# A change to a kernel

A Trainium2 kernel in Tile for eight cores. Each change is traced through the code before it is run; then its result is given, and at the end why.

## The inputs

From the reference program:

~~~python
kernel_name = 'mk_adaln_attn_ffn_d1_seqx_r8_fb44ea'
~~~

The reference program's inputs, by name, type and shape, before any split over the cores:

~~~text
x: bfloat16 [64, 32, 512]
cond_128: bfloat16 [64, 128]
fside_S_0: bfloat16 [32]
L0_cond_W0: bfloat16 [128, 128]
L0_cond_b0: bfloat16 [128]
L0_cond_W1: bfloat16 [128, 128]
L0_cond_b1: bfloat16 [128]
L0_cond_W2: bfloat16 [128, 8]
L0_cond_b2: bfloat16 [8]
L0_cond_weight: bfloat16 [8, 32, 32, 1]
L0_cond_bias_k: bfloat16 [8, 32]
L0_attn_Wq: bfloat16 [512, 512]
L0_attn_Wkv: bfloat16 [512, 32]
L0_attn_Wo: bfloat16 [512, 512]
L0_cond2_weight: bfloat16 [32, 8, 9]
L0_cond2_c_weight: bfloat16 [32, 128]
L0_ffn_W_org: bfloat16 [512, 512]
L0_ffn_lora_down: bfloat16 [8, 512, 64]
L0_ffn_lora_up: bfloat16 [8, 64, 512]
L0_ffn_lora_keys: bfloat16 [8, 128]
L0_ffn_Wq: bfloat16 [128, 512]
~~~

## The kernel

This version passes the check below.

~~~python
import ml_dtypes
import numpy as np
import concourse.bass as bass
from concourse import mybir
from concourse.libnrt import PhysicalAddress, logical_to_physical_core_id
from concourse.replica_groups import get_dma_mask_from_physical
BF = mybir.dt.bfloat16
FP = mybir.dt.float32
HF = mybir.dt.float16
ACTF = mybir.ActivationFunctionType
ALU = mybir.AluOpType
AX = mybir.AxisListType
ET = mybir.EngineType
def input_shard_spec():
    return {
        "x": (("core_a", "core_b", "hbm"), None, None),
        "cond_128": (("core_a", "core_b", "hbm"), None),
    }
def _const_tables():
    p = np.arange(128)
    a = np.zeros((128, 270), np.float32)
    a[:, 0:128] = np.eye(128)
    a[:, 128:132] = (p[:, None] // 32) == np.arange(4)[None, :]
    a[:, 132:136] = 0.25 * (((p[:, None] // 16) % 4) == np.arange(4)[None, :])
    a[:, 136:140] = ((p[:, None] % 32) // 8) == np.arange(4)[None, :]
    a[:, 140:142] = ((p[:, None] // 32) % 2) == np.arange(2)[None, :]
    a[:, 142:270] = (p[:, None] % 32) == (p[None, :] % 32)
    sel = np.zeros((8, 256), np.float32)
    for t in range(2):
        sel[:, 128 * t:128 + 128 * t] = np.arange(8)[:, None] == (4 * t + p[None, :] // 32)
    slopes = np.array([(2.0 ** (-0.25)) ** (i + 1) for i in range(32)], np.float32)
    q = np.arange(32)
    rel = (q[None, :] - q[:, None]).astype(np.float32)
    bias = slopes[None, :, None] * rel[:, None, :]
    bias = np.where((q[None, :] <= q[:, None])[:, None, :], bias, -1e30)
    hi = bias.astype(ml_dtypes.bfloat16)
    lo = np.where(bias > -1e29, bias - hi.astype(np.float32), 0.0)
    b = np.zeros((128, 512), np.float32)
    for j in range(2):
        hs = [8 * n + 4 * j + i for n in (0, 2, 1, 3) for i in range(4)]
        b[64 * j:64 * j + 32] = hi.astype(np.float32)[:, hs].reshape(32, 512)
        b[64 * j + 32:64 * j + 64] = lo[:, hs].reshape(32, 512)
    def split3(z):
        r = []
        for _ in range(3):
            w = z.astype(ml_dtypes.bfloat16).astype(np.float32)
            r.append(w)
            z = z - w
        return np.stack(r)
    c = np.zeros((70, 1152), np.float32)
    for gq in range(8):
        h = 8 * (0, 2, 1, 3)[gq % 4] + 4 * (gq // 4) + p // 32
        k = p % 32
        sl = slice(128 * gq, 128 * gq + 128)
        c[0:16, sl] = np.arange(16)[:, None] == (4 * (gq % 4) + p // 32)[None, :]
        c[32:64, sl] = q[:, None] == k[None, :]
        c[64:67, sl] = split3((slopes[h] * k).astype(np.float32))
        c[67:70, sl] = split3(-slopes[h])
    c[32:64, 1024:] = np.where(q[:, None] > (p % 32)[None, :], -1e30, 0.0)
    c[64:67, 1024:] = 1.0
    c[67:70, 1024:] = (p % 32)[None, :]
    return tuple(z.astype(ml_dtypes.bfloat16) for z in (a, b, sel, c))
def kernel(tc, ins, outs):
    nc = tc.nc
    v, s, g, t_, y_ = nc.vector, nc.scalar, nc.gpsimd, nc.tensor, nc.sync
    out = outs[0]
    ta, tb, ts, tl = _const_tables()
    ca_d = nc.inline_tensor(ta, name="const_a")
    cs_d = nc.inline_tensor(ts, name="const_s")
    cb_d = nc.inline_tensor(tb, name="const_b")
    cl_d = nc.inline_tensor(tl, name="const_l")
    with (
        tc.tile_pool(name="sb", bufs=1) as sb,
        tc.tile_pool(name="psum", bufs=1, space=bass.MemoryType.PSUM) as pp,
    ):
        def sbt(name, shape, dt=BF):
            return sb.tile(shape, dt, name=name, tag=name)
        def ps(t, shape=(128, 512), dt=FP):
            return pp.tile(list(shape), dt, name=f"w{t}", tag=f"w{t}", bufs=2)
        def ps2(t):
            return pp.tile([128, 1024], FP, name=f"S{t}", tag=f"S{t}", bufs=1)
        def bc(ap, dim, n):
            a = ap.unsqueeze(dim)
            sh = list(a.shape)
            sh[dim] = n
            return a.broadcast_to(sh)
        recv = [sbt("recv0", [128, 8, 512])] + [sbt(f"recv1{k}", [128, 8, 256]) for k in range(2)]
        osb = [sbt("osb0", [128, 512])] + [sbt(f"osb1{k}", [128, 256]) for k in range(2)]
        condT, cond = sbt("condT", [128, 8]), sbt("cond", [8, 128])
        W0, W1b, W2b = sbt("W0", [128, 128]), sbt("W1b", [128, 128]), sbt("W2b", [128, 8])
        W2 = sbt("W2", [128, 8], FP)
        b0, b1, b2 = sbt("b0", [1, 128]), sbt("b1", [1, 128]), sbt("b2", [1, 8])
        ca, cb, csel = sbt("ca", [128, 270]), sbt("cb", [128, 512]), sbt("csel", [8, 256])
        cl = sbt("cl", [70, 1152])
        p32, p32c = sbt("p32", [32, 8, 33]), sbt("p32c", [32, 201])
        x = [sbt(f"x{t}", [128, 512]) for t in range(2)]
        Wq, Wkv, Wo = sbt("Wq", [128, 4, 512]), sbt("Wkv", [128, 4, 32]), sbt("Wo", [128, 4, 512])
        Worg, down, up = sbt("Worg", [128, 4, 512]), sbt("down", [128, 8, 4, 64]), sbt("up", [128, 4, 512])
        Wqf, keys = sbt("Wqf", [128, 512]), sbt("keys", [8, 128])
        ones = sbt("ones", [128, 128])
        xp = [sbt(f"xp{t}", [128, 520]) for t in range(2)]
        ysr = [sbt(f"ysr{t}", [128, 4, 4, 32]) for t in range(2)]
        xr = ins["x"].rearrange("(t b) s h -> t (b s) h", t=2)
        dum = sbt("dum", [128, 1], FP)
        v.memset(dum[:], 0.0)
        v.memset(ones[:], 1.0)
        s.activation(dum[:], dum[:], ACTF.Gelu)
        y_.dma_start(out=condT[:], in_=ins["cond_128"].rearrange("b d -> d b"))
        y_.dma_start(out=W0[:], in_=ins["L0_cond_W0"][:, :])
        y_.dma_start(out=b0[:], in_=ins["L0_cond_b0"][:].unsqueeze(0))
        y_.dma_start(out=W1b[:], in_=ins["L0_cond_W1"][:, :])
        y_.dma_start(out=b1[:], in_=ins["L0_cond_b1"][:].unsqueeze(0))
        y_.dma_start(out=p32[:, :, 0:32], in_=ins["L0_cond_weight"].rearrange("k o i one -> o k (i one)"))
        y_.dma_start(out=ca[:], in_=ca_d[:, :])
        y_.dma_start(out=x[0][:], in_=xr[0])
        y_.dma_start(out=Wkv[:], in_=ins["L0_attn_Wkv"].rearrange("(c p) n -> p c n", p=128))
        y_.dma_start(out=x[1][:], in_=xr[1])
        y_.dma_start(out=cb[:], in_=cb_d[:, :])
        y_.dma_start(out=Wq[:], in_=ins["L0_attn_Wq"].rearrange("(c p) n -> p c n", p=128))
        y_.dma_start(out=cl[:], in_=cl_d[:, :])
        wor = ins["L0_attn_Wo"].rearrange("(n m e) o -> n e m o", n=2, m=4)
        for n in range(2):
            y_.dma_start(out=Wo[64 * n:64 * n + 64], in_=wor[n])
        y_.dma_start(out=Worg[:], in_=ins["L0_ffn_W_org"].rearrange("(c p) n -> p c n", p=128))
        y_.dma_start(out=down[:].rearrange("p e c r -> p e (c r)"),
                     in_=ins["L0_ffn_lora_down"].rearrange("e (p c) r -> p e (c r)", c=4))
        y_.dma_start(out=Wqf[:], in_=ins["L0_ffn_Wq"][:, :])
        y_.dma_start(out=up[:], in_=ins["L0_ffn_lora_up"].rearrange("(ch e) r o -> (e r) ch o", e=2))
        g.dma_start(out=W2b[:], in_=ins["L0_cond_W2"][:, :])
        g.dma_start(out=p32[:, :, 32], in_=ins["L0_cond_bias_k"].rearrange("k o -> o k"))
        g.dma_start(out=b2[:], in_=ins["L0_cond_b2"][:].unsqueeze(0))
        g.dma_start(out=csel[:], in_=cs_d[:, :])
        g.dma_start(out=p32c[:, 0:72], in_=ins["L0_cond2_weight"].rearrange("o i t -> o (i t)"))
        g.dma_start(out=p32c[:, 72:200], in_=ins["L0_cond2_c_weight"][:, :])
        g.dma_start(out=p32c[:, 200:201], in_=ins["fside_S_0"][:].unsqueeze(1))
        g.dma_start(out=cond[:], in_=ins["cond_128"][:, :])
        ident = ca[:, 0:128]
        m4, m8, mg, m2 = ca[:, 128:132], ca[:, 132:136], ca[:, 136:140], ca[:, 140:142]
        ind = ca[:, 142:270]
        with (
            tc.collective(replica_groups=[list(range(8))], shared_outs=[r[:] for r in recv], sems=3) as cc,
            tc.manual_schedule(engines={ET.PE, ET.Activation, ET.DVE, ET.Pool}),
        ):
            warm = ps2(1)
            def spin(n):
                for _ in range(n):
                    t_.matmul(warm[:, 0:128], lhsT=ones[:], rhs=ones[:], start=True, stop=True)
            spin(20)
            p1 = ps(0)
            t_.matmul(p1[:, 0:8], lhsT=W0[:], rhs=condT[:], start=True, stop=False)
            t_.matmul(p1[:, 0:8], lhsT=b0[:], rhs=ones[0:1, 0:8], start=False, stop=True)
            h1, h1h, h1l = sbt("h1", [128, 8], FP), sbt("h1h", [128, 8]), sbt("h1l", [128, 8])
            s.activation(h1h[:], p1[:, 0:8], ACTF.Gelu)
            s.activation(h1[:], p1[:, 0:8], ACTF.Gelu)
            v.tensor_tensor(h1l[:], h1[:], h1h[:], ALU.subtract)
            spin(5)
            p2 = ps(1)
            t_.matmul(p2[:, 0:8], lhsT=b1[:], rhs=ones[0:1, 0:8], start=True, stop=False)
            t_.matmul(p2[:, 0:8], lhsT=W1b[:], rhs=h1h[:], start=False, stop=False)
            t_.matmul(p2[:, 0:8], lhsT=W1b[:], rhs=h1l[:], start=False, stop=True)
            h2 = sbt("h2", [128, 8], FP)
            s.activation(h2[:], p2[:, 0:8], ACTF.Gelu)
            s.activation(dum[:], p2[:, 0:1], ACTF.Exp, scale=0.0)
            v.tensor_copy(W2[:], W2b[:])
            spin(3)
            p3 = ps(0)
            t_.matmul(p3[0:8, 0:8], lhsT=h2[:], rhs=W2[:], start=True, stop=False)
            t_.matmul(p3[0:8, 0:8], lhsT=ones[0:1, 0:8], rhs=b2[:], start=False, stop=True)
            prep = ps(1)
            t_.matmul(prep[:, 0:264], lhsT=ind[0:32], rhs=p32[:].rearrange("p k i -> p (k i)"), start=True, stop=True)
            spin(5)
            lm = sbt("lm", [8, 1], FP)
            v.tensor_reduce(lm[:], p3[0:8, 0:8], AX.X, ALU.max, negate=True)
            att16, ls, lr16 = sbt("att16", [8, 8], HF), sbt("ls", [8, 1], FP), sbt("lr16", [8, 1], HF)
            s.activation(att16[:], p3[0:8, 0:8], ACTF.Exp, bias=lm[:], accum_out=ls[:])
            prm = sbt("prm", [128, 8, 33])
            v.tensor_copy(prm[:].rearrange("p k i -> p (k i)"), prep[:, 0:264])
            with nc.allow_low_precision("softmax denominators in fp16, like the weights they scale"):
                v.reciprocal(lr16[:], ls[:])
            patt = ps(0)
            for t in range(2):
                t_.matmul(patt[:, 8 * t:8 * t + 8], lhsT=csel[:, 128 * t:128 * t + 128], rhs=att16[:],
                          start=True, stop=True)
            for t in range(2):
                t_.matmul(patt[:, 16 + t:17 + t], lhsT=csel[:, 128 * t:128 * t + 128], rhs=lr16[:],
                          start=True, stop=True)
            spin(14)
            aggT, dagb = [], []
            attc = sbt("attc", [128, 18], FP)
            lrs = attc[:, 16:18]
            m4r = sbt("m4r", [128, 2, 4], FP)
            for t in range(2):
                tmp = sbt(f"aggtmp{t}", [128, 8, 33], FP)
                if t == 0:
                    v.tensor_tensor(tmp[:], prm[:], bc(patt[:, 0:8], 2, 33), ALU.mult)
                    v.tensor_copy(attc[:], patt[:, 0:18])
                else:
                    g.tensor_tensor(tmp[:], prm[:], bc(attc[:, 8:16], 2, 33), ALU.mult)
                agg = sbt(f"agg{t}", [128, 33], FP)
                v.tensor_reduce(agg[:], tmp[:].rearrange("p k i -> p i k"), AX.X, ALU.add)
                if t == 0:
                    v.tensor_tensor(m4r[:], bc(m4, 1, 2), bc(lrs, 2, 4), ALU.mult)
                agt = sbt(f"agt{t}", [128, 32], FP)
                v.transpose(agt[:], agg[:, 0:32])
                ags = sbt(f"ags{t}", [128, 1], FP)
                v.tensor_tensor(ags[:], agg[:, 32:33], lrs[:, t:t + 1], ALU.mult)
                ab = sbt(f"aggT{t}", [128, 4, 32], HF)
                v.tensor_tensor(ab[:], bc(agt[:], 1, 4), bc(m4r[:, t, :], 2, 32), ALU.mult)
                aggT.append(ab)
                db = sbt(f"dagb{t}", [128, 128], HF)
                s.activation(db[:], ident, ACTF.Copy, scale=ags[:])
                dagb.append(db)
            WkR = sbt("WkR", [128, 4, 128])
            for c in range(4):
                g.tensor_copy(WkR[:, c, :].rearrange("p (h d) -> p h d", h=8), bc(Wkv[:, c, 0:16], 1, 8))
            Rm = [[sbt(f"Rm{t}{j}", [70, 128]) for j in range(2)] for t in range(2)]
            Vb = [sbt(f"Vb{t}", [128, 4, 68]) for t in range(2)]
            for t in range(2):
                g.tensor_copy(Vb[t][:, :, 64:68], bc(m4, 1, 4))
                g.memset(xp[t][:, 0:4], 0.0)
                g.memset(xp[t][:, 516:520], 0.0)
            g.dma_start(out=keys[:], in_=ins["L0_ffn_lora_keys"][:, :])
            for t in range(2):
                g.memset(ysr[t][:], 0.0)
            for t in range(2):
                for j in range(2):
                    g.tensor_copy(Rm[t][j][:], cl[:, 1024:1152])
            S = [None, None]
            st = [dict(), dict()]
            def stage_sb(t):
                sp = ps2(t)
                for hf in range(2):
                    t_.matmul(sp[:, hf * 512:(hf + 1) * 512], lhsT=ind[64 * hf:64 * hf + 64],
                              rhs=cb[64 * hf:64 * hf + 64], start=True, stop=True, skip_group_check=True)
                S[t] = sp
            def stage_a(t):
                pcT = ps(t)
                for c in range(4):
                    cs_ = slice(c * 128, (c + 1) * 128)
                    t_.matmul(pcT[:, cs_], lhsT=x[t][:, cs_], rhs=aggT[t][:].rearrange("p b o -> p (b o)"),
                              start=(c == 0), stop=True, skip_group_check=True)
                t_.matmul(pcT[:].rearrange("p (c n) -> p c n", c=4), lhsT=ones[:], rhs=bc(dagb[t][:], 1, 4),
                          start=False, stop=True, skip_group_check=True)
                cT = sbt(f"cT{t}", [128, 4, 128], HF)
                s.copy(cT[:, 0:2].rearrange("p c n -> p (c n)"), pcT[:, 0:256])
                if t == 0:
                    s.copy(cT[:, 2:4].rearrange("p c n -> p (c n)"), pcT[:, 256:512])
                else:
                    v.tensor_copy(cT[:, 2:4].rearrange("p c n -> p (c n)"), pcT[:, 256:512])
                st[t]["cT"] = cT
            def stage_kv(t):
                cT = st[t]["cT"]
                pkv = ps(t)
                for c in range(4):
                    t_.matmul(pkv[:, 0:128], lhsT=WkR[:, c, :], rhs=cT[:, c, :],
                              start=(c == 0), stop=(c == 3))
                for c in range(4):
                    t_.matmul(pkv[:, 128:144], lhsT=cT[:, c, :], rhs=Wkv[:, c, 16:32], start=(c == 0), stop=(c == 3))
                Kb = sbt(f"Kb{t}", [128, 4, 4, 32], HF)
                v.tensor_tensor(Kb[:], bc(pkv[:, 0:128].rearrange("p (b k) -> p b k", b=4), 2, 4),
                                bc(bc(m8, 1, 4), 3, 32), ALU.mult)
                Ve = sbt(f"Ve{t}", [128, 4, 16], HF)
                Vp = sbt(f"Vp{t}", [128, 16], HF)
                s.copy(Vp[:], pkv[:, 128:144])
                g.tensor_tensor(Ve[:], bc(Vp[:], 1, 4), bc(m4, 2, 16), ALU.mult)
                st[t].update(Ve=Ve, Kb=Kb)
            def stage_q(t, j):
                cT = st[t]["cT"]
                if j == 0:
                    st[t].update(pq=ps(t), qT=sbt(f"qT{t}", [128, 4, 128], HF))
                pq, qT = st[t]["pq"], st[t]["qT"]
                for i in (2 * j, 2 * j + 1):
                    n = (0, 2, 1, 3)[i]
                    for c in range(4):
                        t_.matmul(pq[:, i * 128:(i + 1) * 128], lhsT=Wq[:, c, n * 128:(n + 1) * 128],
                                  rhs=cT[:, c, :], start=(c == 0), stop=(c == 3))
                s.copy(qT[:, 2 * j:2 * j + 2].rearrange("p c n -> p (c n)"), pq[:, 256 * j:256 * j + 256])
            def stage_v(t):
                pv = ps(t)
                t_.matmul(pv[:, 0:64], lhsT=ind, rhs=st[t]["Ve"][:].rearrange("p b d -> p (b d)"), start=True, stop=True)
                Vr = sbt(f"Vr{t}", [128, 4, 16], HF)
                s.copy(Vr[:].rearrange("p b d -> p (b d)"), pv[:, 0:64])
                g.tensor_tensor(Vb[t][:, :, 0:64].rearrange("p b (h d) -> p b h d", h=4), bc(Vr[:], 2, 4),
                                bc(bc(m4, 1, 4), 3, 16), ALU.mult)
            def stage_s(t):
                qT, Kb = st[t]["qT"], st[t]["Kb"]
                for n in range(4):
                    for hf in range(2):
                        for b in range(4):
                            o = hf * 512 + n * 128
                            t_.matmul(S[t][32 * b:32 * b + 32, o:o + 128],
                                      lhsT=qT[64 * hf:64 * hf + 64, n, 32 * b:32 * b + 32],
                                      rhs=Kb[64 * hf:64 * hf + 64, b].rearrange("p h k -> p (h k)"),
                                      start=False, stop=True, skip_group_check=True)
            def stage_stq(t):
                qT, Kb = st[t]["qT"], st[t]["Kb"]
                ST = [ps(t), ps(t)]
                for b in range(4):
                    for j in range(2):
                        t_.matmul(ST[j][:].rearrange("p (n q) -> p n q", n=4)[:, :, 32 * b:32 * b + 32],
                                  lhsT=Kb[64 * j:64 * j + 64, b].rearrange("p h k -> p (h k)"),
                                  rhs=qT[64 * j:64 * j + 64, :, 32 * b:32 * b + 32],
                                  start=(b == 0), stop=True, skip_group_check=True)
                st[t]["ST"] = ST
                st[t]["AT"] = [sbt(f"AT{t}{j}", [128, 4, 128]) for j in range(2)]
            def stage_max(t, j):
                mx = sbt(f"mx{t}{j}", [128, 16])
                s3 = S[t][:].rearrange("p (h k) -> p h k", h=32)
                with nc.allow_low_precision("row max rounded to bf16"):
                    v.tensor_reduce(mx[:], s3[:, 16 * j:16 * j + 16], AX.X, ALU.max, negate=True)
                st[t][f"mx{j}"] = mx
            def stage_mt(t, j):
                mx = st[t][f"mx{j}"]
                pm = S[t][:, 512 * j:512 * j + 64].bitcast(BF)
                t_.transpose(pm[0:16, 0:128], mx[:], ident)
                s.copy(Rm[t][j][0:16, :], pm[0:16, 0:128])
            def stage_ep(t, j):
                ST = st[t]["ST"][j]
                for k in range(4):
                    gq = 4 * j + k
                    t_.matmul(ST[:, 128 * k:128 * k + 128], lhsT=cl[:, 128 * gq:128 * gq + 128], rhs=Rm[t][j][:],
                              start=False, stop=True, skip_group_check=True)
            def stage_ea(t, j):
                s.activation(st[t]["AT"][j][:].rearrange("p g n -> p (g n)"), st[t]["ST"][j][:], ACTF.Exp)
            def stage_av(t, j):
                AT = st[t]["AT"][j]
                if j == 0:
                    st[t]["pO"] = ps2(t)
                    st[t]["oT"] = sbt(f"oT{t}", [128, 4, 128])
                pO = st[t]["pO"]
                for k in range(4):
                    for b in range(4):
                        t_.matmul(pO[32 * b:32 * b + 32, 512 * j + 68 * k:512 * j + 68 * k + 68],
                                  lhsT=AT[:, k, 32 * b:32 * b + 32], rhs=Vb[t][:, b, :],
                                  start=True, stop=True, skip_group_check=True)
            def stage_n(t, j):
                po = st[t]["pO"][:, 512 * j:512 * j + 272].rearrange("p (g n) -> p g n", g=4)
                rD = sbt(f"rD{t}{j}", [128, 4, 4], FP)
                v.reciprocal(rD[:], po[:, :, 64:68])
                on = sbt(f"on{t}{j}", [128, 256])
                v.tensor_tensor(on[:].rearrange("p (g h d) -> p g h d", g=4, h=4),
                                po[:, :, 0:64].rearrange("p g (h d) -> p g h d", h=4), bc(rD[:], 3, 16), ALU.mult)
                st[t][f"on{j}"] = on
            def stage_ot(t, j):
                on, oT = st[t][f"on{j}"], st[t]["oT"]
                pt = ps(t, (128, 1024), BF)
                for k in range(2):
                    t_.transpose(pt[:, 128 * k:128 * k + 128], on[:, 128 * k:128 * k + 128], ident)
                s.copy(oT[:, j::2], pt[:, 0:256].rearrange("p (c n) -> p c n", c=2))
            def stage_o(t):
                oT = st[t]["oT"]
                px = ps(t)
                for c in (0, 2, 1, 3):
                    t_.matmul(px[:], lhsT=oT[:, c, :], rhs=Wo[:, c, :], start=(c == 0), stop=(c == 3))
                v.tensor_tensor(xp[t][:, 4:516], px[:], x[t][:], ALU.add)
            def stage_conv(t):
                yT = sbt(f"yT{t}", [128, 4, 128])
                py = ps2(t)
                for c in range(4):
                    for tt in range(-1, 9):
                        for r in range(2):
                            rs = slice(64 * r, 64 * r + 64)
                            o = py[:, 512 * r + 66 * c:512 * r + 66 * c + 66]
                            if tt < 0:
                                t_.matmul(o, lhsT=ones[rs, :], rhs=dctx[t][rs, :], start=True, stop=False)
                            else:
                                t_.matmul(o, lhsT=xp[t][rs, c + tt:c + tt + 509:4], rhs=Wc[rs, tt, :],
                                          start=False, stop=(tt == 8))
                for r in range(2):
                    pv = py[:, 512 * r:512 * r + 264].rearrange("p (c n) -> p c n", c=4)
                    v.tensor_copy(ysr[t][:, :, 2 * r:2 * r + 2, 0], pv[:, :, 64:66])
                    s.copy(yT[:, :, 64 * r:64 * r + 64], pv[:, :, 0:64])
                st[t]["yT"] = yT
            def stage_pc(t):
                co = st[t]["co"]
                pC = ps(t)
                for c in range(4):
                    t_.matmul(pC[:, 4 * c:4 * c + 4], lhsT=co[:, 2 * c:2 * c + 2, :].rearrange("p e r -> p (e r)"),
                              rhs=ident[:, 0:128:32], start=True, stop=True)
                Cc = sbt(f"Cc{t}", [128, 16], FP)
                v.tensor_copy(Cc[:], pC[:, 0:16])
                st[t]["Cc"] = Cc
            def stage_router(t):
                pl = ps(t)
                for c in range(4):
                    t_.matmul(pl[:, 0:8], lhsT=ysr[t][:, c].rearrange("p b o -> p (b o)"), rhs=G[:, c, :],
                              start=(c == 0), stop=(c == 3))
                rm = sbt(f"rm{t}", [128, 1], FP)
                v.tensor_reduce(rm[:], pl[:, 0:8], AX.X, ALU.max, negate=True)
                re = sbt(f"re{t}", [128, 8], FP)
                rsum = sbt(f"rsum{t}", [128, 1], FP)
                s.activation(re[:], pl[:, 0:8], ACTF.Exp, bias=rm[:], accum_out=rsum[:])
                rr = sbt(f"rr{t}", [128, 1], FP)
                v.reciprocal(rr[:], rsum[:])
                co = sbt(f"co{t}", [128, 8, 64])
                v.tensor_scalar(co[:], bc(re[:], 2, 64), rr[:], None, ALU.mult)
                st[t]["co"] = co
            def stage_h(t):
                yT = st[t]["yT"]
                ph = ps(t)
                for n in range(4):
                    for c in range(4):
                        t_.matmul(ph[:, n * 128:(n + 1) * 128],
                                  lhsT=downc[:, c, n * 128:(n + 1) * 128], rhs=yT[:, c, :],
                                  start=(c == 0), stop=(c == 3))
                st[t]["ph"] = ph
            def stage_hs(t):
                ph, Cc = st[t]["ph"], st[t]["Cc"]
                hs = sbt(f"hs{t}", [128, 4, 128])
                v.tensor_tensor(hs[:].rearrange("p c (b n) -> p (c b) n", b=4),
                                ph[:].rearrange("p (cb n) -> p cb n", n=32), bc(Cc[:], 2, 32), ALU.mult)
                st[t]["hs"] = hs
            def stage_base(t):
                yT = st[t]["yT"]
                po = ps2(t)
                for c in range(4):
                    t_.matmul(po[:, 0:512], lhsT=yT[:, c, :], rhs=WoT[:, c, :], start=(c == 0), stop=(c == 3))
                st[t]["po"] = po
            def stage_out(t):
                po, hs = st[t]["po"], st[t]["hs"]
                pieces = [(0, 0, 512)] if t == 0 else [(1, 0, 256), (2, 256, 512)]
                for k, lo_, hi_ in pieces:
                    for c in range(4):
                        t_.matmul(po[:, lo_:hi_], lhsT=hs[:, c, :], rhs=up[:, c, lo_:hi_], start=False, stop=(c == 3),
                                  skip_group_check=True)
                    v.tensor_tensor(osb[k][:], po[:, lo_:hi_], xp[t][:, 4 + lo_:4 + hi_], ALU.add)
            def send(pieces, first):
                for arm in tc.SwitchCoreId([ET.Pool], n=128):
                    r = arm.logical % 8
                    root = logical_to_physical_core_id(arm.logical - r, arm.pa.node_id)
                    rpa = PhysicalAddress.from_phys(root)
                    for k in pieces:
                        if r != 0:
                            cc.remote_dma(recv[k][:, r], osb[k][:], pid=rpa.pnc, routing_id=rpa.rid,
                                          dma_engine_mask=get_dma_mask_from_physical(arm.pa.phys, root),
                                          remote_sem=cc.sems[k])
                        else:
                            if first and k == pieces[0]:
                                cc.wait_entry_barrier(synchronizes=[])
                            tot = sum(
                                bin(get_dma_mask_from_physical(
                                    logical_to_physical_core_id(arm.logical + q, arm.pa.node_id), arm.pa.phys)).count("1")
                                for q in range(1, 8))
                            cc.wait_inc(cc.sems[k], tot, acquire=[recv[k][:]])
            cj = [sbt(f"cj{t}", [128, 128], FP) for t in range(2)]
            prm2 = sbt("prm2", [128, 457])
            ETr, Wc = sbt("convET", [128, 9, 32]), sbt("Wc", [128, 9, 66])
            E = sbt("convE", [128, 9, 4, 8])
            wsum = sbt("wsum", [128, 9], FP)
            dctx = [sbt(f"dctx{t}", [128, 66]) for t in range(2)]
            cs = [sbt(f"cs{t}", [128, 1], FP) for t in range(2)]
            def prep_conv_a():
                pm = ps(1)
                t_.matmul(pm[:, 0:201], lhsT=ind[0:32], rhs=p32c[:], start=True, stop=True, skip_group_check=True)
                for t in range(2):
                    t_.matmul(pm[:, 201 + 128 * t:329 + 128 * t], lhsT=csel[:, 128 * t:128 * t + 128], rhs=cond[:],
                              start=True, stop=True)
                s.copy(prm2[:], pm[:, 0:457])
                wv = prm2[:, 0:72].rearrange("p (i t) -> p t i", i=8)
                g.tensor_tensor(E[:], bc(wv, 2, 4), bc(bc(mg, 1, 9), 3, 8), ALU.mult)
                for t in range(2):
                    g.tensor_tensor(cj[t][:], prm2[:, 201 + 128 * t:329 + 128 * t], prm2[:, 72:200], ALU.mult)
            def prep_conv_b():
                v.transpose(ETr[:].rearrange("p t o -> p (t o)"), E[:].rearrange("p t a b -> p (t a b)"))
                g.tensor_tensor(Wc[:, :, 0:64].rearrange("p t (b o) -> p t b o", b=2), bc(ETr[:], 2, 2),
                                bc(bc(m2, 1, 9), 3, 32), ALU.mult)
            def prep_conv_c():
                v.tensor_reduce(wsum[:], ETr[:], AX.X, ALU.add)
                g.tensor_tensor(Wc[:, :, 64:66], bc(wsum[:], 2, 2), bc(m2, 1, 9), ALU.mult)
            def prep_ctx(t):
                v.tensor_reduce(cs[t][:], cj[t][:], AX.X, ALU.add)
            def prep_dctx(t):
                g.tensor_tensor(cs[t][:], cs[t][:], prm2[:, 200:201], ALU.add)
                for r in range(2):
                    rs = slice(64 * r, 64 * r + 64)
                    g.tensor_scalar(dctx[t][rs, 0:64], ident[rs, rs], cs[t][rs], None, ALU.mult)
                g.tensor_scalar(dctx[t][:, 64:66], m2, cs[t][:], None, ALU.mult)
            G = sbt("G", [128, 4, 8])
            def prep_router(t):
                pk = ps(t)
                t_.matmul(pk[:, 0:8], lhsT=keys[:], rhs=ident[0:8, 0:8], start=True, stop=True)
                kT = sbt("kT", [128, 8])
                s.copy(kT[:], pk[:, 0:8])
                for c in range(4):
                    t_.matmul(pk[:, 64 + 8 * c:72 + 8 * c], lhsT=Wqf[:, c::4], rhs=kT[:], start=True, stop=True)
                s.activation(G[:].rearrange("p c e -> p (c e)"), pk[:, 64:96], ACTF.Copy,
                             scale=float(1.0 / (32.0 * np.sqrt(128.0))))
            WoT = sbt("WoT", [128, 4, 512])
            downc = sbt("downc", [128, 4, 512])
            def prep_wot(c):
                pw = ps(c % 2, (128, 1024), BF)
                for oc in range(4):
                    t_.transpose(pw[:, oc * 128:(oc + 1) * 128], Worg[:, oc, c::4], ident)
                s.copy(WoT[:, c, :], pw[:, 0:512])
            stage_a(0)
            stage_sb(0)
            stage_a(1)
            stage_kv(0)
            stage_q(0, 0)
            stage_q(0, 1)
            stage_kv(1)
            prep_conv_a()
            stage_q(1, 0)
            stage_s(0)
            stage_q(1, 1)
            stage_v(0)
            stage_stq(0)
            stage_max(0, 0)
            prep_conv_b()
            stage_max(0, 1)
            stage_sb(1)
            stage_v(1)
            stage_mt(0, 0)
            stage_s(1)
            stage_ep(0, 0)
            stage_mt(0, 1)
            stage_stq(1)
            stage_max(1, 0)
            stage_max(1, 1)
            stage_ea(0, 0)
            stage_ep(0, 1)
            stage_mt(1, 0)
            stage_ea(0, 1)
            stage_ep(1, 0)
            stage_av(0, 0)
            stage_mt(1, 1)
            stage_ea(1, 0)
            stage_ep(1, 1)
            stage_av(0, 1)
            for t in range(2):
                prep_ctx(t)
            prep_dctx(0)
            stage_n(0, 0)
            stage_ea(1, 1)
            stage_n(0, 1)
            stage_ot(0, 0)
            stage_av(1, 0)
            stage_n(1, 0)
            stage_ot(0, 1)
            stage_av(1, 1)
            stage_n(1, 1)
            prep_conv_c()
            stage_o(0)
            stage_ot(1, 0)
            stage_ot(1, 1)
            for c in range(4):
                g.tensor_copy(downc[:, c, :].rearrange("p (e r) -> p e r", e=8), down[:, :, c, :])
            prep_dctx(1)
            stage_o(1)
            prep_router(0)
            prep_wot(1)
            prep_wot(0)
            stage_conv(0)
            stage_router(0)
            prep_wot(3)
            prep_wot(2)
            stage_h(0)
            stage_pc(0)
            stage_base(0)
            stage_hs(0)
            stage_out(0)
            send([0], True)
            stage_conv(1)
            stage_router(1)
            stage_h(1)
            stage_pc(1)
            stage_base(1)
            stage_hs(1)
            stage_out(1)
            send([1, 2], False)
        o4 = out.rearrange("(r t b) s h -> t (b s) r h", r=8, t=2)
        for arm in tc.SwitchCoreId([ET.SP], n=128):
            if arm.logical % 8 == 0:
                for k, t, lo_, hi_ in ((0, 0, 0, 512), (1, 1, 0, 256), (2, 1, 256, 512)):
                    y_.dma_start(out=o4[t][:, 0, lo_:hi_], in_=osb[k][:])
                    y_.dma_start(out=o4[t][:, 1:8, lo_:hi_], in_=recv[k][:, 1:8])
~~~

## The check

Each version is built for the chip and then run in the instruction-level simulator with its race detector on. The run must end, and the outputs must be finite and agree with the reference within bounds. A version can fail by a data race, a semaphore race, a deadlock, NaN or inf, wrong values, a read of memory that it has not written, or a refusal by the build. The simulator fills memory that was never written with NaN and refuses most reads of bytes that still belong to an earlier tile. Tile gives a tile its slot at its first write; tiles of one tag take their slots in the order in which the code first writes them, while other ready work may be reordered; a deadlock over slots is found when the kernel is built.

## Change 1, to the kernel above

~~~diff
--- before.py
+++ after.py
@@ -84,8 +84,8 @@
             sh = list(a.shape)
             sh[dim] = n
             return a.broadcast_to(sh)
-        recv = [sbt("recv0", [128, 8, 512])] + [sbt(f"recv1{k}", [128, 8, 256]) for k in range(2)]
-        osb = [sbt("osb0", [128, 512])] + [sbt(f"osb1{k}", [128, 256]) for k in range(2)]
+        recv = [sbt(f"recv{k}", [128, 8, 256]) for k in range(4)]
+        osb = [sbt(f"osb{k}", [128, 256]) for k in range(4)]
         condT, cond = sbt("condT", [128, 8]), sbt("cond", [8, 128])
         W0, W1b, W2b = sbt("W0", [128, 128]), sbt("W1b", [128, 128]), sbt("W2b", [128, 8])
         W2 = sbt("W2", [128, 8], FP)
@@ -138,7 +138,7 @@
         m4, m8, mg, m2 = ca[:, 128:132], ca[:, 132:136], ca[:, 136:140], ca[:, 140:142]
         ind = ca[:, 142:270]
         with (
-            tc.collective(replica_groups=[list(range(8))], shared_outs=[r[:] for r in recv], sems=3) as cc,
+            tc.collective(replica_groups=[list(range(8))], shared_outs=[r[:] for r in recv], sems=4) as cc,
             tc.manual_schedule(engines={ET.PE, ET.Activation, ET.DVE, ET.Pool}),
         ):
             warm = ps2(1)
@@ -234,49 +234,50 @@
                               rhs=cb[64 * hf:64 * hf + 64], start=True, stop=True, skip_group_check=True)
                 S[t] = sp
             def stage_a(t):
-                pcT = ps(t)
-                for c in range(4):
-                    cs_ = slice(c * 128, (c + 1) * 128)
-                    t_.matmul(pcT[:, cs_], lhsT=x[t][:, cs_], rhs=aggT[t][:].rearrange("p b o -> p (b o)"),
-                              start=(c == 0), stop=True, skip_group_check=True)
-                t_.matmul(pcT[:].rearrange("p (c n) -> p c n", c=4), lhsT=ones[:], rhs=bc(dagb[t][:], 1, 4),
-                          start=False, stop=True, skip_group_check=True)
                 cT = sbt(f"cT{t}", [128, 4, 128], HF)
-                s.copy(cT[:, 0:2].rearrange("p c n -> p (c n)"), pcT[:, 0:256])
-                if t == 0:
-                    s.copy(cT[:, 2:4].rearrange("p c n -> p (c n)"), pcT[:, 256:512])
-                else:
-                    v.tensor_copy(cT[:, 2:4].rearrange("p c n -> p (c n)"), pcT[:, 256:512])
+                for j in range(2):
+                    pcT = ps(t)
+                    for k in range(2):
+                        c = 2 * j + k
+                        t_.matmul(pcT[:, 128 * k:128 * k + 128], lhsT=x[t][:, c * 128:(c + 1) * 128],
+                                  rhs=aggT[t][:].rearrange("p b o -> p (b o)"),
+                                  start=(k == 0), stop=True, skip_group_check=True)
+                    t_.matmul(pcT[:, 0:256].rearrange("p (c n) -> p c n", c=2), lhsT=ones[:], rhs=bc(dagb[t][:], 1, 2),
+                              start=False, stop=True, skip_group_check=True)
+                    (s.copy, v.tensor_copy)[j](cT[:, 2 * j:2 * j + 2].rearrange("p c n -> p (c n)"), pcT[:, 0:256])
                 st[t]["cT"] = cT
+            pkvs = []
             def stage_kv(t):
                 cT = st[t]["cT"]
-                pkv = ps(t)
+                if t == 0:
+                    pkvs.append(ps2(1))
+                pkv = pkvs[0][:, 512 * t:512 * t + 512]
                 for c in range(4):
                     t_.matmul(pkv[:, 0:128], lhsT=WkR[:, c, :], rhs=cT[:, c, :],
                               start=(c == 0), stop=(c == 3))
                 for c in range(4):
                     t_.matmul(pkv[:, 128:144], lhsT=cT[:, c, :], rhs=Wkv[:, c, 16:32], start=(c == 0), stop=(c == 3))
                 Kb = sbt(f"Kb{t}", [128, 4, 4, 32], HF)
+                Vp = sbt(f"Vp{t}", [128, 16], HF)
+                Ve = sbt(f"Ve{t}", [128, 4, 16], HF)
                 v.tensor_tensor(Kb[:], bc(pkv[:, 0:128].rearrange("p (b k) -> p b k", b=4), 2, 4),
                                 bc(bc(m8, 1, 4), 3, 32), ALU.mult)
-                Ve = sbt(f"Ve{t}", [128, 4, 16], HF)
-                Vp = sbt(f"Vp{t}", [128, 16], HF)
-                s.copy(Vp[:], pkv[:, 128:144])
+                v.tensor_copy(Vp[:], pkv[:, 128:144])
                 g.tensor_tensor(Ve[:], bc(Vp[:], 1, 4), bc(m4, 2, 16), ALU.mult)
                 st[t].update(Ve=Ve, Kb=Kb)
             def stage_q(t, j):
                 cT = st[t]["cT"]
                 if j == 0:
-                    st[t].update(pq=ps(t), qT=sbt(f"qT{t}", [128, 4, 128], HF))
-                pq, qT = st[t]["pq"], st[t]["qT"]
-                for i in (2 * j, 2 * j + 1):
-                    n = (0, 2, 1, 3)[i]
+                    st[t]["qT"] = sbt(f"qT{t}", [128, 4, 128], HF)
+                pq, qT = ps(t), st[t]["qT"]
+                for i in range(2):
+                    n = j + 2 * i
                     for c in range(4):
                         t_.matmul(pq[:, i * 128:(i + 1) * 128], lhsT=Wq[:, c, n * 128:(n + 1) * 128],
                                   rhs=cT[:, c, :], start=(c == 0), stop=(c == 3))
-                s.copy(qT[:, 2 * j:2 * j + 2].rearrange("p c n -> p (c n)"), pq[:, 256 * j:256 * j + 256])
+                s.copy(qT[:, 2 * j:2 * j + 2].rearrange("p c n -> p (c n)"), pq[:, 0:256])
             def stage_v(t):
-                pv = ps(t)
+                pv = ps(1)
                 t_.matmul(pv[:, 0:64], lhsT=ind, rhs=st[t]["Ve"][:].rearrange("p b d -> p (b d)"), start=True, stop=True)
                 Vr = sbt(f"Vr{t}", [128, 4, 16], HF)
                 s.copy(Vr[:].rearrange("p b d -> p (b d)"), pv[:, 0:64])
@@ -368,8 +369,9 @@
                                           start=False, stop=(tt == 8))
                 for r in range(2):
                     pv = py[:, 512 * r:512 * r + 264].rearrange("p (c n) -> p c n", c=4)
-                    v.tensor_copy(ysr[t][:, :, 2 * r:2 * r + 2, 0], pv[:, :, 64:66])
-                    s.copy(yT[:, :, 64 * r:64 * r + 64], pv[:, :, 0:64])
+                    e = (s.copy, v.tensor_copy)[r]
+                    e(yT[:, :, 64 * r:64 * r + 64], pv[:, :, 0:64])
+                    e(ysr[t][:, :, 2 * r:2 * r + 2, 0], pv[:, :, 64:66])
                 st[t]["yT"] = yT
             def stage_pc(t):
                 co = st[t]["co"]
@@ -414,16 +416,19 @@
                 yT = st[t]["yT"]
                 po = ps2(t)
                 for c in range(4):
-                    t_.matmul(po[:, 0:512], lhsT=yT[:, c, :], rhs=WoT[:, c, :], start=(c == 0), stop=(c == 3))
+                    for k in range(2):
+                        t_.matmul(po[:, 512 * k:512 * k + 256], lhsT=yT[:, c, :], rhs=WoT[:, c, 256 * k:256 * k + 256],
+                                  start=(c == 0), stop=(c == 3))
                 st[t]["po"] = po
             def stage_out(t):
                 po, hs = st[t]["po"], st[t]["hs"]
-                pieces = [(0, 0, 512)] if t == 0 else [(1, 0, 256), (2, 256, 512)]
-                for k, lo_, hi_ in pieces:
+                for k in range(2):
+                    cs_ = slice(256 * k, 256 * k + 256)
                     for c in range(4):
-                        t_.matmul(po[:, lo_:hi_], lhsT=hs[:, c, :], rhs=up[:, c, lo_:hi_], start=False, stop=(c == 3),
-                                  skip_group_check=True)
-                    v.tensor_tensor(osb[k][:], po[:, lo_:hi_], xp[t][:, 4 + lo_:4 + hi_], ALU.add)
+                        t_.matmul(po[:, 512 * k:512 * k + 256], lhsT=hs[:, c, :], rhs=up[:, c, cs_],
+                                  start=False, stop=True, skip_group_check=True)
+                    v.tensor_tensor(osb[2 * t + k][:], po[:, 512 * k:512 * k + 256],
+                                    xp[t][:, 4 + 256 * k:260 + 256 * k], ALU.add)
             def send(pieces, first):
                 for arm in tc.SwitchCoreId([ET.Pool], n=128):
                     r = arm.logical % 8
@@ -499,15 +504,15 @@
             stage_q(0, 0)
             stage_q(0, 1)
             stage_kv(1)
-            prep_conv_a()
             stage_q(1, 0)
             stage_s(0)
             stage_q(1, 1)
-            stage_v(0)
             stage_stq(0)
             stage_max(0, 0)
+            stage_max(0, 1)
+            stage_v(0)
+            prep_conv_a()
             prep_conv_b()
-            stage_max(0, 1)
             stage_sb(1)
             stage_v(1)
             stage_mt(0, 0)
@@ -559,7 +564,7 @@
             stage_base(0)
             stage_hs(0)
             stage_out(0)
-            send([0], True)
+            send([0, 1], True)
             stage_conv(1)
             stage_router(1)
             stage_h(1)
@@ -567,10 +572,12 @@
             stage_base(1)
             stage_hs(1)
             stage_out(1)
-            send([1, 2], False)
+            send([2, 3], False)
         o4 = out.rearrange("(r t b) s h -> t (b s) r h", r=8, t=2)
         for arm in tc.SwitchCoreId([ET.SP], n=128):
             if arm.logical % 8 == 0:
-                for k, t, lo_, hi_ in ((0, 0, 0, 512), (1, 1, 0, 256), (2, 1, 256, 512)):
+                for k in range(4):
+                    t, lo_ = k // 2, 256 * (k % 2)
+                    hi_ = lo_ + 256
                     y_.dma_start(out=o4[t][:, 0, lo_:hi_], in_=osb[k][:])
                     y_.dma_start(out=o4[t][:, 1:8, lo_:hi_], in_=recv[k][:, 1:8])
~~~

### Trace

1. The hunks, in order:
   - `recv`/`osb` become four [128,8,256] and four [128,256] pieces. `sems` goes from 3 to 4.
   - `stage_a` uses two `ps(t)` tiles of 256 columns each; the second half of cT is always copied on DVE.
   - `stage_kv` puts `pkv` in the two halves of one `ps2(1)` tile (tag S1), and Vp moves to DVE.
   - `stage_q` takes a `ps(t)` per j.
   - `stage_v` takes `ps(1)` for both t.
   - `stage_conv` evacuates r=0 on ACT and r=1 on DVE.
   - `stage_base`/`stage_out` split each row tile over two banks.
   - `prep_conv_a`, `stage_v(0)` and `stage_max(0, 1)` are reordered.
   - The sends become [0,1] and [2,3], and the output loop covers four pieces.

2. Space. recv was 8192 + 2·4096 = 16384 B per partition and is now 4·4096 = 16384. osb was 1024 + 2·512 = 2048 and is now 4·512 = 2048. PSUM is still w0 ×2, w1 ×2, S0 two banks, S1 two banks: 8 banks. Nothing grows. The names `recv0..3` and `osb0..3` meet no other tag.

3. `stage_a` bits. For j=0, c is 0 and 1; for j=1, c is 2 and 3, from `c = 2 * j + k`. `start=(k == 0)` clears the bank's written bits. k=1 without start writes columns 128:256, where bits are clear, and so overwrites. The dagb matmul covers 0:256 with bits set, and so adds. The Trainium skill's PSUM page gives exactly this rule, and here each half has its own bank. The rhs `bc(dagb[t][:], 1, 2)` is [128,2,128], matching the output view. cT receives 0:2 and 2:4; both halves are written before `stage_kv` reads them.

4. Could ACT and DVE collide in `stage_a`? j=0 and j=1 are two live tiles of one tag with bufs=2, hence two banks. ACT reads one and DVE the other. No shared bank.

5. Slots of w0. First writes: p1, p3, patt, a0j0, a0j1, q00, q01, ST0, ST1, then `stage_ot(0, 0)`.
   - a0j0 needs p3 done (lm and att16, long issued).
   - a0j1 needs patt done: `tmp` for t=0 and the `attc` copy, both ahead on DVE.
   - q00 needs the ACT copy of a0j0; q01 needs the DVE copy of a0j1.
   - That DVE copy sits behind the t=1 aggregation, which waits on Pool's `aggtmp1`, which waits only on `attc`. No edge returns to PE's stage_a.
   - ST0 and ST1 need the two q copies, issued on ACT before.
   
   Every release has an earlier place in program order than the write that needs it.

6. Slots of w1: p2, prep, a1j0, a1j1, q10, q11, v(0), pm, v(1), ST0, ST1.
   - v(0) waits for the copy of q10, pm for that of q11, and v(1) for `s.copy(Vr0)`.
   - ST0 and ST1 of t=1 need pm's copy into `prm2` and the Vr1 copy.
   - ACT order is q10, q11, Vr0, prm2, Vr1, Rm00, Rm01, then the exps. PE order is q11, stq(0), v(0), pm, sb(1), v(1), mt(0,0), s(1), ep(0,0), mt(0,1), stq(1).
   
   ACT needs nothing from behind stq(1) before these copies. No cycle.

7. Slot of S1, bufs=1: `warm`, the pkv tile, then `S[1]`. Is `warm` written again after pkv's first write? The last is `spin(14)`, ahead of the stages. pkv readers are Kb0, Vp0, Kb1 and Vp1, all on DVE. `stage_sb(1)` comes after `stage_kv(1)` in code, so its wait is met by DVE work in front. Between them DVE holds max(0,0), max(0,1) and the `ETr` transpose; the transpose waits on Pool's E, ACT's prm2 and PE's pm, and pm precedes sb(1). Kb1 and Vp1 precede them all anyway. Closed by the order of the stage calls.

8. pkv indices. t=0 is columns 0:512, t=1 is 512:1024: one bank each. In a bank the 0:128 group ends at c=3 before `pkv[:, 128:144]` starts. The second start clears only bits, and the finished data stays for the read. PE writing t=1 while DVE reads t=0 touches different banks. Kb still has one PSUM input, with `m8` in SBUF. Vp goes through SBUF before Pool's Ve, so Pool never touches PSUM.

9. `stage_q`. Old positions held n = 0,2,1,3. Now j=0 gives `n = j + 2 * i` = 0,2 and j=1 gives 1,3, copied to qT[:, 0:2] and [:, 2:4]. The order is preserved, so the bias tables still match.

10. Reorder. max(0,0) and max(0,1) read S[0] after stage_s(0); mt(0,0), which overwrites S[0] bank 0, is still later. `prm2` is written by `prep_conv_a` ahead of prep_conv_b, prep_ctx and prep_dctx. Pool order becomes Vb0, E, cj0, cj1, Wc, Vb1. Vb1 waits on ACT's Vr1 copy, which follows `prm2` on ACT; nothing before it needs Vb1.

11. `stage_conv`. py for r=0 lies in bank 0 and r=1 in bank 1 (`512 * r`), so ACT and DVE read different banks. Shapes: yT[:, :, 64r:64r+64] is [128,4,64]; the ysr slice is [128,4,2], equal to `pv[:, :, 64:66]`. Both column halves of yT and both ysr pairs are written before stage_h and the router. The destinations are SBUF, so bf16 is legal.

12. `stage_base`. Columns 0:256 and 512:768 are different banks, so two open groups with their own start do not clear each other. c runs 0..3 with k alternating. `stage_out` adds into the same columns with start=False, bits set. WoT and `up` slices are 256k:256k+256; xp is 4:260 and 260:516, the row's 512 columns. While DVE reads bank 0, PE fills bank 1. `osb[2 * t + k]` writes 0,1 then 2,3, before the matching sends.

13. Semaphores. Each piece k has its own `cc.sems[k]`, k=0..3, with four allocated. `tot` sums the senders' masks per piece, and each sender issues one transfer per piece. On r=0 the entry barrier is taken at k=0 only (`first and k == pieces[0]`), before the first wait. Core 0's Pool then blocks on pieces 0 and 1; senders wait on their own osb, not on core 0's later work. No Pool instruction is printed between the sends, so conv(1) on core 0 is not held up. The builder's handling of a fourth semaphore is not printed, but the count matches the uses.

14. Output. k=0..3 gives t=0,0,1,1 and lo=0,256,0,256: every column of both row tiles exactly once. `recv[k][:, 1:8]` is what the remotes wrote; slot 0 is unread and comes from osb.

15. Weighing. No fault stands. The riskiest new access is `pkv` in the single S1 slot between `warm` and `S[1]`; `stage_kv(1)` standing before `stage_sb(1)`, with all readers on DVE ahead, closes it. The forecast is a pass, with leftover doubt on slot timing and the remote pieces.

Verdict before the run: it passes the check (chance of passing: 89 in 100).

### Result

The version passed the check.

## Why change 1 passed

A near version deadlocked:

~~~text
concourse.bass_interp.DeadlockException: Deadlock detected!
Tile w0_468 (needed by I-469, InstMatmult from kernel.py::281) is waiting for a slot of tag 'w0' (without tag= or offset=, a tile's tag is its name) of pool 'psum' (bufs=2); all of that tag's slots are held by w0_452, w0_453.
If the tiles on a line above must be live at the same time, raise bufs= for their tag or give some of them another tag.
Core 0, ins I-471, InstTensorCopy from kernel.py::283 deadlocked waiting for instruction I-469, InstMatmult from kernel.py::281 to complete in instruction I-471
[cut]
~~~

From that version to this one:

~~~diff
--- before.py
+++ after.py
@@ -278,5 +278,5 @@
                 s.copy(qT[:, 2 * j:2 * j + 2].rearrange("p c n -> p (c n)"), pq[:, 0:256])
             def stage_v(t):
-                pv = ps(t)
+                pv = ps(1)
                 t_.matmul(pv[:, 0:64], lhsT=ind, rhs=st[t]["Ve"][:].rearrange("p b d -> p (b d)"), start=True, stop=True)
                 Vr = sbt(f"Vr{t}", [128, 4, 16], HF)
~~~

The easiest place to break was the reorder that puts `stage_v(0)` after `stage_stq(0)`. `ST = [ps(t), ps(t)]` fills both w0 slots. They come free only after `stage_ea(0, 0)` and `stage_ea(0, 1)` have read them, and those reads need the `stage_ep` matmuls, which stand behind `stage_v(0)` on PE.

`pv = ps(1)` takes v(0) out of that tag. In w1 its slot was held by the first `pq` of t=1, whose `s.copy(qT...` stands earlier on ACT. For t=1, `stage_v(1)` precedes `stage_stq(1)`, so it needs no change.

The near version differs only in `pv = ps(t)`. Its message says w0_468, needed by matmul I-469, waits on 'w0' (bufs=2), all slots held by w0_452 and w0_453. By the hunk header, line 281 is the `pv` matmul and line 283 the copy into `Vr`. The two holders are the `ST` pair: these are the last two w0 tiles that the code writes before `pv`, and their consecutive numbers fit `ST = [ps(t), ps(t)]`. The rule comes from that message plus the `manual_schedule` order of the code: a tile written on PE must not wait for a slot whose release needs later PE work. In the kernel before the change, `pv = ps(t)` was safe because `stage_v(0)` stood before `stage_stq(0)`.

On a chip. No chip run of this version is shown, and a pass in the simulator leaves that open.

The trace in hindsight. Step 6 decided it: it puts v(0) in w1, where it "waits for the copy of q10", and step 5 rightly lists no v(0) in w0. The trace did not name what `ps(t)` would have done; it ranked the S1 slot as riskiest instead.

Step 13 is false: "Core 0's Pool then blocks on pieces 0 and 1". `cc.wait_inc(cc.sems[k], tot, acquire=[recv[k][:]])` only declares a coming count and holds no engine; the later reads of `recv[k]` wait.

Step 5 is false in "`aggtmp1`, which waits only on `attc`": that instruction also reads `prm`, which DVE writes earlier, so the conclusion stands.

The pass settles the doubts on slot timing and the fourth semaphore, which are matters of the build, and the doubt on the remote pieces for the simulator only.

To carry over. When a stage is moved past one that takes every slot of a PSUM tag in a manually scheduled kernel, check that the moved stage's tile does not need that tag while its holders are released only by later work on the same engine.
